# A change to a kernel

A Trainium2 kernel in raw Bass. Each change is traced through the code before it is run; then its result is given, and at the end why.

## The inputs

From the reference program:

~~~python
kernel_name = 'mk_hybrid_d1_jaxref_r8_6d8276'
~~~

The reference program's inputs, by name, type and shape:

~~~text
L0_attn_a_x: float32 [4, 1024, 256]
L0_attn_a_W_rvk: float32 [768, 256]
L0_attn_a_W_out: float32 [256, 256]
L0_attn_a_time_decay: float32 [256]
L0_attn_a_time_first: float32 [256]
L0_attn_b_wq: float32 [256, 256]
L0_attn_b_bq: float32 [256]
L0_attn_b_wk: float32 [256, 256]
L0_attn_b_bk: float32 [256]
L0_attn_b_wv: float32 [256, 256]
L0_attn_b_bv: float32 [256]
L0_attn_b_wg: float32 [256, 256]
L0_attn_b_bg: float32 [256]
L0_attn_b_wo: float32 [256, 256]
L0_attn_b_bo: float32 [256]
L0_attn_b_gn_w: float32 [256]
L0_attn_b_gn_b: float32 [256]
L0_attn_b_gamma: float32 [16]
L0_ffn_router_w: float32 [256, 64]
L0_ffn_router_bias: float32 [64]
L0_ffn_wg: float32 [64, 256, 64]
L0_ffn_wu: float32 [64, 256, 64]
L0_ffn_wd: float32 [64, 64, 256]
L0_ffn_swg: float32 [2, 256, 256]
L0_ffn_swu: float32 [2, 256, 256]
L0_ffn_swd: float32 [2, 256, 256]
~~~

## The kernel

This version passes the check below. Parts that the changes do not touch are left out, as marked.

~~~python
from contextlib import ExitStack
import concourse.bass as bass
from concourse import mybir
P = 128
F32 = mybir.dt.float32
BF16 = mybir.dt.bfloat16
I32 = mybir.dt.int32
U32 = mybir.dt.uint32
ALU = mybir.AluOpType
ACT = mybir.ActivationFunctionType
AX_X = mybir.AxisListType.X
EPS = 1e-5
# ... lines 13 to 42 left out
class Chain:
    def __init__(self, engine, sem, per_turn=0, turn=0, before=0):
        self.engine, self.sem, self.n = engine, sem, 0
        self.base = per_turn * turn + before
# ... lines 47 to 58 left out
def time_mix(nc, k, x, w_rvk, w_out, time_decay, time_first):
    B, T, C = x.shape
    TB = T // P
    CH = C // P
    N = 512
    BLK = N // P
    HALVES = B * T // N
    UNITS = HALVES * CH
    RING = 4
# ... lines 68 to 75 left out
    first = arena.take(CH)
# ... lines 77 to 102 left out
    with ExitStack() as ctx:
        sem = Sems(nc, ctx, "mix")
# ... lines 105 to 107 left out
        def sums(engine, steps, n):
            b, h, c = place(n)
            i, before = n % RING, slice(h * N, (h + 1) * N)
            engine.wait_ge(sem("pq_ready"), n + 1)
            engine.wait_ge(sem("exp1"), n + 1)
            engine.tensor_tensor(num[:, i, :], wa[:, i, :], p[:, b % 2, c, before], ALU.mult)
            steps.step(engine.tensor_tensor(wa[:, i, :], wa[:, i, :], q[:, b % 2, c, before], ALU.mult))
# ... lines 115 to 129 left out
        def _(act):
            act.dma_start(decay, time_decay.rearrange("(h p) -> p h", p=P), allow_slow_non_contiguous=True)\
                .then_inc(sem("tm"), 16)
            act.dma_start(first, time_first.rearrange("(h p) -> p h", p=P), allow_slow_non_contiguous=True)\
# ... lines 134 to 261 left out
        def _(dve):
# ... lines 263 to 270 left out
            def leads():
# ... lines 272 to 275 left out
                steps.link(dve.tensor_tensor(lead, first, decay, ALU.subtract))
# ... lines 277 to 289 left out
            def differences(n):
                _, h, c = place(n)
                before, after = slice(h * N, (h + 1) * N), slice(h * N + 1, (h + 1) * N + 1)
# ... lines 293 to 296 left out
                dve.scalar_tensor_tensor(delta[:, n % RING, :], pk[:, :], decay[:, c:c + 1], o[:, c, before],
# ... lines 298 to 316 left out
                for j in range(2):
                    dve.wait_ge(sem("op_full"), 2 * g + j + 1)
                    tiles = k.res[:, BLK * g + 2 * j:BLK * g + 2 * j + 2, :]
                    dve.tensor_tensor(tiles, tiles, banks[j][:, :].rearrange("p (j c) -> p j c", c=C), ALU.add)\
                        .then_inc(sem("op_read"), 1)
            statistics(0)
            leads()
            statistics(1)
            statistics(2)
            differences(0)
            for n in range(UNITS + 4):
                if n + 1 < UNITS:
                    differences(n + 1)
                if n % 2 == 1 and (n + 5) // 2 < HALVES:
                    statistics((n + 5) // 2)
                if n < UNITS:
                    states(n)
                if n % 2 == 1 and n >= 5:
                    add_output((n - 5) // 2)
                if 2 <= n < UNITS + 2:
                    outputs(n - 2)
                if n == UNITS - 1:
                    sums(dve, steps, n).then_inc(sem("last_sums"), 1)
            dve.wait_ge(sem("op_read"), 2 * HALVES)
class Slots:
    TAIL = 8
    NOWHERE = 32768
    def __init__(self, nc, tokens, width, experts, choices):
        self.tiles = tokens * choices // P + experts
        self.pairs = tokens * choices
        assert self.pairs <= self.NOWHERE
        self.x = [nc.dram_tensor(f"slots_x{turn}", (self.tiles * P, width + tail), F32, kind="Internal").ap()
                  for turn, tail in ((1, 0), (2, self.TAIL))]
        self.y = nc.dram_tensor("slots_y", (self.tiles * P, width), F32, kind="Internal").ap()
        self.y_of = nc.dram_tensor("pairs_y", (self.pairs, width), F32, kind="Internal").ap()
        self.expert = nc.dram_tensor("slots_expert", (self.tiles,), I32, kind="Internal").ap()
class Choices:
    def __init__(self, k, sem, ring, transfers, first=0):
        self.k, self.sem, self.ring, self.transfers, self.first = k, sem, ring, transfers, first
        self.G, self.K = ring.shape[1], ring.shape[2]
# ... lines 357 to 367 stand in the diff
            pool.indirect_dma_start(out=self.ring[:, t % self.G, i, :], in_=self.k.slots.y, out_offset=None,
                                    in_offset=bass.IndirectOffsetOnAxis(ap=self.k.slot[:, t, i:i + 1], axis=0))\
                .then_inc(self.sem(f"in{t % self.G}_{i % 2}"), 16)
    def load(self, sp, t):
        self.free(sp, t)
        rows = self.k.slots.y_of.rearrange("(t p i) d -> t p i d", p=P, i=self.K)
        sp.dma_start(self.ring[:, t % self.G], rows[t]).then_inc(self.sem(f"in{t % self.G}_0"), 16)
    def add_pair(self, dve, pair, turn, place):
        for i in range(self.K):
            self.add_part(dve, pair, turn, place, i)
    def add_part(self, dve, pair, turn, place, i):
        k = self.k
        for j in range(2):
            if i == 0:
                for parity in range(min(self.transfers, 2)):
                    transfers = self.transfers // 2 if self.transfers > 1 else 1
                    dve.wait_ge(self.sem(f"in{place + j}_{parity}"), 16 * transfers * turn + 16 * transfers)
            else:
                dve.wait_ge(self.sem("added"), 2 * self.K * (pair - self.first // 2) + 2 * i + j - 1)
            tile = one_tile(k.res, 2 * pair + j)
            weight = k.gate[:, bass.ds(2 * pair + j, 1), i:i + 1].rearrange("p o i -> p (o i)")
            dve.scalar_tensor_tensor(tile, self.ring[:, place + j, i, :], weight, tile, ALU.mult, ALU.add)\
                .then_inc(self.sem("added"), 1)
    def settled(self, dve, pairs):
        dve.wait_ge(self.sem("added"), 2 * self.K * (pairs - self.first // 2))
def experts(nc, k, phase, turn, scatters, early, sum_tiles, router_w, router_bias, w_gu, w_d, sw_gu, sw_d, out=None):
    NT, D = k.res.shape[1], k.res.shape[2]
    E = router_w.shape[1]
    F = w_d.shape[1]
    K = 4
    KH = D // P
    BLK = 4
    N = BLK * P
    NB = NT // BLK
    SH = sw_d.shape[0] // P
    NX = k.slots.tiles
    slots = k.slots
    x_slots = slots.x[scatters]
    FB = early
    FFN_LATER = range(FB, NB)
    W = x_slots.shape[1]
# ... lines 409 to 420 left out
    ends = arena.take(NB, E)
# ... lines 422 to 431 left out
    rstd = arena.take(NB, BLK)
    offset = arena.take(NB, BLK)
# ... lines 434 to 452 left out
    tile_expert_i = arena.take(2).bitcast(I32)
    sd = arena.take(SH, D)
    rw = arena.take(KH, E)
    bias = arena.take(BLK, E)
    stats = arena.take(BLK, 6)
    moments = arena.take(NB, BLK, 2)
    best = arena.take(BLK, 8)
    which = arena.take(BLK, 8).bitcast(U32)
    choices_of = arena.take(BLK, K)
    xnt += [arena.take(KH, N) for _ in range(TRING - 1)]
    sg = arena.take(2, N)
    sht = arena.take(HRING, N)
    assert arena.at <= k.ZERO_AT
    arena.at = at_experts
    XRING, XTRING, YRING, RING = (8, 2, 4, 8) if scatters else (5, 3, 4, 8)
    HTRING = 3 if scatters else 4
    xin = arena.take(XRING, 2, W)
    xt = arena.take(XTRING, 2 * KH * P)
    weights = arena.take(3, 2, KH, 2 * F)
    sig = arena.take(2, 2 * P)
    ht = arena.take(HTRING, 2 * P)
    wd_pair = arena.take(HTRING, D)
    ytile = arena.take(YRING, 2, D)
    if scatters:
        every_expert = arena.take(NX).bitcast(I32)
        hits = arena.take(4, K)
        target = arena.take(4)
        goes_to = every_expert
    elif out is None:
        assert arena.at <= k.ZERO_AT + 64
    G = 8
    if sum_tiles:
        arena.at = 0
        chosen_y = arena.take(G, K, D)
        late_sgu = arena.take(KH, 2 * SH * P)
        late_sd = arena.take(SH, D)
        late_xn = arena.take(max(len(FFN_LATER), 1), BLK, D)
        late_xnt = arena.take(2, KH * N).rearrange("p r (h n) -> p r h n", n=N)
        GRING, LATE_HRING = 3, 2 * SH
        late_sg = arena.take(GRING, N)
# ... lines 493 to 499 stand in the diff
        sem = Sems(nc, ctx, phase)
        wide = [ctx.enter_context(nc.psum_tensor(f"{phase}_wide{i}", [P, 2, N], F32)) for i in range(2)]
        narrow = [ctx.enter_context(nc.psum_tensor(f"{phase}_narrow{i}", [P, N], F32)) for i in range(4)]
        tp = narrow[0][:, :]
        down_ps = narrow[1][:, :].rearrange("p (j d) -> p j d", d=D)
        lg = narrow[2][:, 0:BLK * E].rearrange("p (j e) -> p j e", e=E)
        ranks = narrow[3][:, :].rearrange("p (j e) -> p j e", e=E)
        gate_ps = [wide[i][:, 0, :] for i in range(2)]
        up_ps = [wide[i][:, 1, :] for i in range(2)]
        def tp_of(n, h):
            return narrow[1][:, :] if n == 0 and h else tp
        handed = {"slots": sem("slots_handed"), "y": sem("y_handed")}
        def hand_over(engine, what):
            engine.sem_inc(handed[what], 1)
            engine.wait_ge(handed[what], 5)
        def route_sync(sp):
            sp.dma_start(rw, router_w.rearrange("(h p) n -> p h n", p=P)).then_inc(sem("rw"), 16)
            for j in range(BLK):
                sp.dma_start(bias[:, j, :], router_bias.rearrange("(o e) -> o e", o=1).to_broadcast([P, E]))\
                    .then_inc(sem("rw"), 16)
            sp.dma_start(sgu, sw_gu.rearrange("(h p) n -> p h n", p=P)).then_inc(sem("shared_w"), 16)
            sp.dma_start(sd, sw_d.rearrange("(j p) n -> p j n", p=P)).then_inc(sem("shared_w"), 16)
            sp.dma_start(wgu, w_gu.rearrange("(h p) e n -> p h e n", p=P)).then_inc(sem("wgu"), 16)
            def load_down(first, end):
                sp.dma_start(wd[0:F, first:end], w_d[first:end].rearrange("e f d -> f e d")).then_inc(k.wd_in, 16)
            assert XN_END % D == 0 and SGU_END % D == 0
            for n in range(NB):
                if n == NB - 2:
                    sp.wait_ge(sem("tile_expert"), 1)
                    sp.dma_start(slots.expert.rearrange("(p j) -> p j", j=2), tile_expert_i[0:NX // 2])\
                        .then_inc(sem("expert_out"), 16)
                    sp.wait_ge(sem("expert_out"), 16)
                    sp.dma_start(expert_row[0:1], slots.expert.rearrange("(o n) -> o n", o=1)).then_inc(sem("expert_in"), 16)
                if n == NB - 1:
                    sp.wait_ge(sem("gu_full"), SH * FB)
                    load_down(XN_END // D, SGU_END // D)
# ... lines 536 to 542 stand in the diff
            hand_over(sp, "slots")
        def route_tensor(pe):
            def transposes(n, h):
                pe.wait_ge(sem("xn_done"), BLK * (n + 1))
                if n:
                    pe.wait_ge(sem("tp_read"), KH * n + h)
                for j in range(BLK):
                    last = pe.transpose(tp_of(n, h)[:, j * P:(j + 1) * P], xn[:, BLK * n + j, h * P:(h + 1) * P],
                                        k.ident[:, :])
                last.then_inc(sem("tp_full"), 1)
            def logits(n):
                pe.wait_ge(sem("tp_read"), KH * (n + 1))
                if n:
                    pe.wait_ge(sem("lg_copied"), n)
                for j in range(BLK):
                    for h in range(KH):
                        last = pe.matmul(lg[:, j, :], xnt[n % TRING][:, h, j * P:(j + 1) * P], rw[:, h, :],
                                         start=h == 0, stop=h == KH - 1)
                last.then_inc(sem("lg_full"), 1)
            def rank(n):
                pe.wait_ge(sem("chosen_ready"), n + 1)
                if n:
                    pe.wait_ge(sem("ranks_read"), n)
                pe.matmul(ranks[:, 0:BLK, :], k.tri_bf[:, :], chosen[:, :], start=True, stop=False, skip_group_check=True)
                for back in range(1, BLK):
                    pe.matmul(ranks[:, back:BLK, :], k.ones_bf[:, :], chosen[:, 0:(BLK - back) * E],
                              start=False, stop=back == BLK - 1, skip_group_check=True)
                for j in range(BLK):
                    last = pe.matmul(ranks[:, BLK, :], k.ones_bf[:, :], chosen[:, j * E:(j + 1) * E],
                                     start=j == 0, stop=j == BLK - 1, skip_group_check=True)
                last.then_inc(sem("ranked"), 1)
            def gate_up(n, j):
                q = SH * n + j
                pe.wait_ge(sem("tp_read"), KH * (n + 1))
                if q >= 2:
                    pe.wait_ge(sem("sht_ready"), q - 1)
                for bank, at in ((gate_ps[q % 2], j * P), (up_ps[q % 2], (SH + j) * P)):
                    for h in range(KH):
                        last = pe.matmul(bank[:, :], sgu[:, h, at:at + P], xnt[n % TRING][:, h, :],
                                         start=h == 0, stop=h == KH - 1)
# ... lines 583 to 610 left out
            for n in range(FB):
                a = n + AHEAD
                gate_up(n, 2)
                if a < NB:
                    transposes(a, 0)
                gate_up(n, 3)
                if a < NB:
# ... lines 618 to 620 left out
                if a < NB:
# ... lines 622 to 625 left out
                if a < NB:
                    rank(a)
                down(n, 1)
            pe.wait_ge(sem("tp_full"), KH * NB)
            pe.wait_ge(sem("lg_full"), NB)
            pe.wait_ge(sem("ranked"), NB)
# ... lines 632 to 634 left out
        def route_scalar(act):
# ... lines 636 to 674 left out
            for n in range(FB):
                a = n + AHEAD
                silu(n, 2)
                if a < NB:
                    keep_transposes(a, 0)
                silu(n, 3)
                if a < NB:
                    keep_transposes(a, 1)
                if n + 1 < FB:
                    silu(n + 1, 0)
                if a < NB:
                    keep_logits(a)
                if n + 1 < FB:
                    silu(n + 1, 1)
                if a + 1 < NB:
                    normalise(a + 1)
            act.preload_act_table(ACT.Exp)
            act.wait_ge(sem("gates_shifted"), 1)
            act.activation(gate, gate, ACT.Exp).then_inc(sem("gate_exps"), 1)
            act.wait_ge(sem("xn_done"), BLK * NB)
            act.wait_ge(sem("tp_read"), KH * NB)
            act.wait_ge(sem("lg_copied"), NB)
            act.wait_ge(sem("sg_ready"), SH * FB)
            act.wait_ge(sem("gate_exps"), 1)
            hand_over(act, "slots")
        def route_gpsimd(pool):
            pool.iota(tile_no[0:NX // 2], [[P, 2]], base=0, channel_multiplier=2 * P,
                      allow_small_or_imprecise_dtypes=True).then_inc(sem("tables"), 1)
            powers = Chain(pool, sem("power_steps"))
            def power(first, end):
                pool.wait_ge(sem("var_ready"), end)
                powers.link(pool.tensor_tensor(rstd[:, first:end], rstd[:, first:end],
                                               k.minus_half[:, 0:BLK * (end - first)].rearrange("p (n j) -> p n j", j=BLK),
                                               ALU.pow))
                pool.tensor_tensor(offset[:, first:end], offset[:, first:end], rstd[:, first:end], ALU.mult)\
                    .then_inc(sem("moments_ready"), end - first)
            if scatters:
                pool.iota(xn[:, :, D + K:D + 2 * K], [[K * P, NT], [1, K]], base=-slots.NOWHERE, channel_multiplier=K,
                          allow_small_or_imprecise_dtypes=True).then_inc(sem("tables"), 1)
            power(0, 1)
            power(1, 2)
            power(2, 5)
            pool.wait_ge(k.slots_zeroed, 16 * k.ZEROINGS * (1 + scatters))
            pool.wait_ge(sem("tables"), 2 if scatters else 1)
            for n in range(NB):
                pool.wait_ge(sem("xn_done"), BLK * (n + 1))
                pool.wait_ge(sem("slots_ready"), n + 1)
# ... lines 722 to 730 stand in the diff
            hand_over(pool, "slots")
        def route_vector(dve):
            steps = Chain(dve, sem("steps"))
            def statistics(n):
                for j in range(BLK):
                    steps.step(dve.bn_stats(stats[:, j, :], k.res[:, BLK * n + j, :]))
                steps.settled()
                for j in range(BLK):
                    steps.step(dve.bn_aggr(moments[:, n, j], stats[:, j, :]))
                steps.settled()
                steps.step(dve.tensor_scalar(rstd[:, n], moments[:, n, :, 1], EPS, None, ALU.add))
                steps.link(dve.tensor_scalar(offset[:, n], moments[:, n, :, 0], -1.0, None, ALU.mult))
                dve.sem_inc(sem("var_ready"), 1)
            def normalise_first(first):
                dve.wait_ge(sem("moments_ready"), 1)
                for j in range(first, BLK):
                    dve.tensor_scalar(xn[:, j, 0:D], k.res[:, j, :], rstd[:, 0, j:j + 1], offset[:, 0, j:j + 1],
                                      ALU.mult, ALU.add).then_inc(sem("xn_done"), 1)
            def choose(n):
                hots = hot[n % LRING]
                by_choice = hots.rearrange("p (t i) e -> p t i e", i=K)
                sums = chosen.rearrange("p (t e) -> p t e", e=E)
                dve.wait_ge(sem("lg_full"), n + 1)
                steps.link(dve.tensor_tensor(biased, lg[:, :, :], bias, ALU.add))
                dve.sem_inc(sem("lg_biased"), 1)
                for j in range(BLK):
                    steps.step(dve.max(best[:, j, :], biased[:, j, :]))
                steps.settled()
                for j in range(BLK):
                    steps.step(dve.max_index(which[:, j, :], best[:, j, :], biased[:, j, :]))
                steps.settled()
                choice = xn[:, BLK * n:BLK * (n + 1), D:D + K] if scatters else choices_of
                steps.link(dve.tensor_copy(choice, which[:, :, 0:K]))
                steps.link(dve.tensor_tensor(by_choice,
                                             k.iota64[:, 0:E].unsqueeze(1).unsqueeze(1).to_broadcast([P, BLK, K, E]),
                                             choice.unsqueeze(3).to_broadcast([P, BLK, K, E]), ALU.is_equal))
                steps.link(dve.tensor_tensor(sums, by_choice[:, :, 0, :], by_choice[:, :, 1, :], ALU.add))
                for i in range(2, K):
                    steps.link(dve.tensor_tensor(sums, sums, by_choice[:, :, i, :], ALU.add))
                dve.sem_inc(sem("chosen_ready"), 1)
# ... lines 771 to 832 left out
            def name_pages():
                HALF = NX // 2
                passed = picked.rearrange("p t e -> p (t e)")[0:HALF, 0:NB * E]
# ... lines 836 to 861 left out
            for n in range(FB):
# ... lines 863 to 866 left out
                if a <= NB:
# ... lines 868 to 871 left out
                if a < NB:
# ... lines 873 to 876 left out
                if a < NB:
                    slots_of(a)
                if a == NB - 1:
                    name_pages()
            add_down(FB - 1, 1)
            steps.link(dve.tensor_reduce(gate_max, gate, AX_X, ALU.max))
            steps.link(dve.tensor_tensor(gate, gate, gate_max.unsqueeze(2).to_broadcast([P, NT, K]), ALU.subtract))
            dve.sem_inc(sem("gates_shifted"), 1)
            dve.wait_ge(sem("gate_exps"), 1)
            steps.link(dve.tensor_reduce(gate_sum, gate, AX_X, ALU.add))
            steps.link(dve.reciprocal(gate_sum, gate_sum))
            steps.link(dve.tensor_tensor(gate, gate, gate_sum.unsqueeze(2).to_broadcast([P, NT, K]), ALU.mult))
            dve.wait_ge(sem("sht_ready"), SH * FB)
            dve.wait_ge(sem("down_read"), 2 * FB)
            hand_over(dve, "slots")
        def exp_sem(name):
            return sem("exp_" + name)
        xt_ps, h_ps, y_ps = narrow[0:2], narrow[2:4], wide
        x_v = x_slots.rearrange("(s p t) d -> s p t d", p=P, t=2)
        y_v = slots.y.rearrange("(s p t) d -> s p t d", p=P, t=2)
        NP = NX // 2
        HIDDEN, DOWN = 2, 4
        Y_LANDED = 32 if scatters else 16
        assert NP % RING == 0
        def load_experts(engine, held, first):
            row = expert_row[0:1, 2 * first:2 * (first + RING)]
            _, values = nc.values_load_multi_w_load_instructions(
                row, engines=[engine], min_val=0, max_val=E - 1,
                skip_runtime_bounds_check_because="tile_expert is an index below 64 by its mask")
            for at in range(RING):
                held[first + at] = values[2 * at:2 * at + 2]
        def copy_weights(engine, expert, n, j):
            return engine.tensor_copy(weights[:, n % 3, j], wgu[:, :, bass.ds(expert, 1), :].rearrange("p h o n -> p h (o n)"))
        def down_of(expert):
            return wd[0:F, bass.ds(expert, 1), :].rearrange("p o n -> p (o n)")
        def experts_sync(sp):
            def load(n):
                if n >= XRING:
                    sp.wait_ge(exp_sem("xt_full"), n - XRING + 1)
                    if scatters:
                        sp.wait_ge(exp_sem("targets"), (n - XRING) // 2 + 1)
                sp.dma_start(xin[:, n % XRING], x_v[n]).then_inc(exp_sem(f"x_in{n % XRING}"), 16)
# ... lines 919 to 925 stand in the diff
                sp.dma_start(every_expert, slots.expert.rearrange("(o n) -> o n", o=1).to_broadcast([P, NX]))\
                    .then_inc(exp_sem("every_expert"), 16)
            for n in range(2, XRING):
                load(n)
            first, end = BLK * (NB - 1) * W // D, BLK * NB * W // D
            sp.dma_start(wd[0:F, first:end], w_d[first:end].rearrange("e f d -> f e d")).then_inc(k.wd_in, 16)
            if scatters:
                for n in range(XRING, NP):
                    load(n)
            else:
                for s in range(NP + DOWN):
                    if s + XRING < NP:
                        load(s + XRING)
                    if s >= DOWN:
                        store(s - DOWN)
            hand_over(sp, "y")
        def experts_tensor(pe):
            def transposes(n):
                pe.wait_ge(exp_sem(f"x_in{n % XRING}"), 16 * (n // XRING + 1))
                if n >= 2:
                    pe.wait_ge(exp_sem("xt_read"), n - 1)
                for j in range(2):
                    for h in range(KH):
                        last = pe.transpose(xt_ps[n % 2][:, (j * KH + h) * P:(j * KH + h + 1) * P],
                                            xin[:, n % XRING, j, h * P:(h + 1) * P], k.ident[:, :])
                last.then_inc(exp_sem("xt_full"), 1)
            def hidden(n):
                pe.wait_ge(exp_sem("weights_ready"), 2 * (n + 1))
                pe.wait_ge(exp_sem("xt_read"), n + 1)
                if n >= 2:
                    pe.wait_ge(exp_sem("ht_ready"), n - 1)
                for j in range(2):
                    for h in range(KH):
                        last = pe.matmul(h_ps[n % 2][:, j * P:(j + 1) * P], weights[:, n % 3, j, h, :],
                                         xt[:, n % XTRING, (j * KH + h) * P:(j * KH + h + 1) * P],
                                         start=h == 0, stop=h == KH - 1)
                last.then_inc(exp_sem("h_full"), 1)
            def down(n):
                pe.wait_ge(exp_sem("ht_ready"), n + 1)
                for j in range(2):
# ... lines 966 to 986 left out
            pe.wait_ge(exp_sem("y_full"), NP)
            hand_over(pe, "y")
        def experts_scalar(act):
            act.preload_act_table(ACT.Silu)
            held = {}
            load_experts(mybir.EngineType.Activation, held, 0)
            def keep_xt(n):
                act.wait_ge(exp_sem("xt_full"), n + 1)
                if n >= XTRING:
                    act.wait_ge(exp_sem("h_full"), n - XTRING + 1)
                act.activation(xt[:, n % XTRING], xt_ps[n % 2][:, :], ACT.Copy).then_inc(exp_sem("xt_read"), 1)
            def silu(n):
                act.wait_ge(exp_sem("h_full"), n + 1)
                if n >= 2:
                    act.wait_ge(exp_sem("ht_ready"), n - 1)
                act.activation(sig[F:2 * F, n % 2], h_ps[n % 2][0:F, 0:2 * P], ACT.Silu).then_inc(exp_sem("sig_ready"), 1)
            def stage_down(n):
                if n == 0:
                    act.wait_ge(k.wd_in, 16 * WD_LOADS * turn)
                if n and n % RING == 0:
                    load_experts(mybir.EngineType.Activation, held, n)
                if n >= HTRING:
                    act.wait_ge(exp_sem("y_full"), n - HTRING + 1)
                for j in range(0 if scatters else 1, 2):
                    act.activation(wd_pair[j * F:(j + 1) * F, n % HTRING, :], down_of(held[n][j]), ACT.Copy)\
                        .then_inc(exp_sem(f"wd_ready{j}"), 1)
            for s in range(NP + HIDDEN):
                if s < NP:
                    keep_xt(s)
                if s >= HIDDEN:
                    silu(s - HIDDEN)
                    stage_down(s - HIDDEN)
            act.wait_ge(exp_sem("xt_read"), NP)
            act.wait_ge(exp_sem("sig_ready"), NP)
            act.wait_ge(exp_sem("wd_ready1"), NP)
            if scatters:
                act.wait_ge(exp_sem("wd_ready0"), NP)
            hand_over(act, "y")
        def experts_gpsimd(pool):
            if scatters:
                for n in range(NP):
# ... lines 1028 to 1033 stand in the diff
                            oob_is_err=False, out_offset=bass.IndirectOffsetOnAxis(
                                ap=goes_to[:, 2 * n + j:2 * n + j + 1], axis=0))\
                            .then_inc(exp_sem(f"y_out{n % YRING}"), 16)
                hand_over(pool, "y")
                return
            held = {}
            def gate_up(n):
                if n % RING == 0:
                    load_experts(mybir.EngineType.Pool, held, n)
                if n >= 3:
                    pool.wait_ge(exp_sem("h_full"), n - 2)
                for j in range(2):
                    copy_weights(pool, held[n][j], n, j).then_inc(exp_sem("weights_ready"), 1)
            def stage_down(n):
                if n == 0:
                    pool.wait_ge(k.wd_in, 16 * WD_LOADS * turn)
                if n >= HTRING:
                    pool.wait_ge(exp_sem("y_full"), n - HTRING + 1)
                pool.tensor_copy(wd_pair[0:F, n % HTRING, :], down_of(held[n][0])).then_inc(exp_sem("wd_ready0"), 1)
            for s in range(NP + HIDDEN):
                if s < NP:
                    gate_up(s)
                if s >= HIDDEN:
                    stage_down(s - HIDDEN)
            pool.wait_ge(exp_sem("weights_ready"), 2 * NP)
            pool.wait_ge(exp_sem("wd_ready0"), NP)
            hand_over(pool, "y")
        def experts_vector(dve):
            held = {}
            steps = Chain(dve, exp_sem("target_steps"))
            def gate_up(n):
                if n % RING == 0:
                    load_experts(mybir.EngineType.DVE, held, n)
                if n >= 3:
                    dve.wait_ge(exp_sem("h_full"), n - 2)
                for j in range(2):
                    copy_weights(dve, held[n][j], n, j).then_inc(exp_sem("weights_ready"), 1)
            def find_targets(n):
                for i in range(2):
                    dve.wait_ge(exp_sem(f"x_in{(n + i) % XRING}"), 16 * ((n + i) // XRING + 1))
                tails = xin[:, n % XRING:n % XRING + 2, :, D:].rearrange("p s t d -> p (s t) d")
# ... lines 1075 to 1089 left out
            def keep_y(n):
                dve.wait_ge(exp_sem("y_full"), n + 1)
                if n >= YRING:
                    dve.wait_ge(exp_sem(f"y_out{n % YRING}"), Y_LANDED * (n // YRING))
                dve.tensor_copy(ytile[:, n % YRING], y_ps[n % 2][:, :, 0:D]).then_inc(exp_sem("y_kept"), 1)
# ... lines 1095 to 1118 left out
        choices = Choices(k, sum_sem, chosen_y, 1 if scatters else K)
# ... lines 1120 to 1122 left out
        def sum_sync(sp):
# ... lines 1124 to 1126 left out
            if scatters:
                for place in range(YRING):
                    sp.wait_ge(exp_sem(f"y_out{place}"), Y_LANDED * NP // YRING)
                for t in range(sum_tiles):
                    choices.load(sp, t)
            if out is not None:
                view = out.rearrange("b (t p) c -> p (b t) c", p=P)
                for n in range(NB):
# ... lines 1135 to 1137 left out
                sp.wait_ge(sum_sem("stored"), 16 * NB)
# ... lines 1139 to 1189 left out
            def normalise(m):
                n = FB + m
                for j in range(BLK):
                    last = act.activation(late_xn[:, m, j, :], k.res[:, BLK * n + j, :], ACT.Identity,
                                          bias=offset[:, n, j:j + 1], scale=rstd[:, n, j:j + 1])
                last.then_inc(sum_sem("xn_done"), 1)
            def keep_transposes(m, h):
                act.wait_ge(sum_sem("tp_full"), KH * m + h + 1)
                if m >= 2:
                    act.wait_ge(sum_sem("gu_full"), SH * (m - 1))
                act.activation(late_xnt[:, m % 2, h, :], tp[:, :], ACT.Copy).then_inc(sum_sem("tp_read"), 1)
            def silu(q):
                act.wait_ge(sum_sem("gu_full"), q + 1)
                if q >= GRING:
                    act.wait_ge(sum_sem("sht_ready"), q - GRING + 1)
                act.activation(late_sg[:, q % GRING, :], late_gate_ps[q % GRING][:, :], ACT.Silu).then_inc(sum_sem("sg_ready"), 1)
            normalise(0)
            for m in range(1, LATE):
                if m <= 2:
                    keep_transposes(m - 1, 0)
                    keep_transposes(m - 1, 1)
                normalise(m)
            if LATE <= 2:
                keep_transposes(LATE - 1, 0)
                keep_transposes(LATE - 1, 1)
            for q in range(SH):
                silu(q)
            for m in range(LATE):
                if m + 1 < LATE:
                    silu(SH * (m + 1))
                    silu(SH * (m + 1) + 1)
                if m + 2 < LATE:
                    keep_transposes(m + 2, 0)
                if m + 1 < LATE:
                    silu(SH * (m + 1) + 2)
                    silu(SH * (m + 1) + 3)
                if m + 2 < LATE:
                    keep_transposes(m + 2, 1)
        def sum_gpsimd(pool):
            if not scatters:
# ... lines 1230 to 1236 stand in the diff
                if q >= LATE_HRING:
                    dve.wait_ge(sum_sem("down_full"), 2 * ((q - LATE_HRING) // SH + 1))
                dve.tensor_tensor(late_sht[:, q % LATE_HRING, :], late_sg[:, q % GRING, :], late_up_ps[q % GRING][:, :], ALU.mult)\
                    .then_inc(sum_sem("sht_ready"), 1)
            def add_choices(pair):
                if pair >= PAIRS * FB:
                    dve.wait_ge(sum_sem("down_read"), pair - PAIRS * FB + 1)
                choices.add_pair(dve, pair, 2 * pair // G, 2 * pair % G)
            def add_down(m, half):
                dve.wait_ge(sum_sem("down_full"), 2 * m + half + 1)
                at = BLK * (FB + m) + 2 * half
                tiles = k.res[:, at:at + 2, :]
                dve.tensor_tensor(tiles, tiles, down_ps[:, :, :], ALU.add).then_inc(sum_sem("down_read"), 1)
            assert FB == 6 and PAIRS == 2
            if scatters:
                for pair in range(SUMMED):
                    add_choices(pair)
                    if 1 <= pair <= SH * LATE:
                        multiply(pair - 1)
                    if pair == 6:
                        add_down(0, 0)
                    if 9 <= pair <= 11:
                        add_down((pair - 8) // 2, (pair - 8) % 2)
            else:
                assert SUMMED == 4
                add_choices(0)
                multiply(0)
                multiply(1)
                add_choices(1)
                for q in range(2, 6):
                    multiply(q)
                add_choices(2)
                add_down(0, 0)
                multiply(6)
                multiply(7)
                add_choices(3)
                add_down(0, 1)
                for half in range(2):
                    add_down(1, half)
        block = ctx.enter_context(nc.Block())
# ... lines 1277 to 1301 left out
def retention(nc, k, w_qk, w_vg, w_o, b_q, b_k, b_vg, b_o, gn_w, gn_b, gamma, batches, zeroes):
    B = batches
    NT, D = k.res.shape[1], k.res.shape[2]
    TB = NT // B
# ... lines 1306 to 1310 left out
    BLK = 4
    N = BLK * P
# ... lines 1313 to 1349 left out
    W = 3 * P + 1
# ... lines 1351 to 1365 left out
    with ExitStack() as ctx:
        sem = Sems(nc, ctx, "ret")
        choices = Choices(k, sem, chosen_y, k.gate.shape[2], first=TB)
# ... lines 1369 to 1381 left out
        def tp_project(b, h, first):
            return h if first else H + TP_TURN * (b - 1) + TB + h
# ... lines 1384 to 1395 left out
        def _(sp):
# ... lines 1397 to 1427 left out
            for pair in range(TB // 2, PAIRS) if zeroes else ():
                sp.wait_ge(sem("added"), 2 * choices.K * (pair + 1 - TB // 2))
# ... lines 1430 to 1432 left out
        def _(pe):
            def transpose_x(b, h, first=False):
                pe.wait_ge(sem("tp_read"), tp_project(b, h, first) + 1)
# ... lines 1436 to 1527 left out
            for h in range(H):
                transpose_x(0, h, first=True)
# ... lines 1530 to 1557 left out
        def _(act):
# ... lines 1559 to 1567 left out
            def copy_xt(b, h, first=False):
                act.wait_ge(sem("tp_full"), tp_project(b, h, first) + 1)
# ... lines 1570 to 1572 left out
                act.wait_ge(sem("tp_read"), tp_project(b, h, first) + 2)
# ... lines 1574 to 1612 left out
            for h in range(H):
                normalise(0, h)
                copy_xt(0, h, first=True)
# ... lines 1616 to 1645 left out
        def _(pool):
            thirds = values.rearrange("p t g (s d) -> p (t g) s d", d=DH)
            pool.memset(thirds[:, :, 1, :], 0.0).then_inc(sem("values_cleared"), 1)
            pool.memset(blocks, 1.0).then_inc(sem("blocks"), 1)
            pool.memset(reverse, 0.0).then_inc(sem("reverse"), 1)
            pool.wait_ge(sem("reverse"), 1)
            pool.affine_select(out=reverse, in_=reverse, compare_op=ALU.not_equal, fill=1.0, base=1 - P,
                               pattern=[[1, P]], channel_multiplier=1).then_inc(sem("reverse"), 1)
            pool.wait_ge(sem("blocks"), 1)
            cells = blocks.rearrange("p (a b) -> p a b", b=DH)
            pool.affine_select(out=cells, in_=cells, compare_op=ALU.is_ge, fill=0.0, base=0,
                               pattern=[[-DH, HC], [0, DH]], channel_multiplier=1).then_inc(sem("blocks"), 1)
            pool.wait_ge(sem("blocks"), 2)
            pool.affine_select(out=cells, in_=cells, compare_op=ALU.is_ge, fill=0.0, base=DH - 1,
                               pattern=[[DH, HC], [0, DH]], channel_multiplier=-1).then_inc(sem("blocks"), 1)
            powers_made = Chain(pool, sem("power_steps"))
            def layernorm_power(n):
                pool.wait_ge(sem("var_ready"), n + 1)
                powers_made.link(pool.tensor_tensor(rstd, rstd, k.minus_half[:, 0:BLK], ALU.pow))
                pool.tensor_tensor(offset, offset, rstd, ALU.mult).then_inc(sem("rstd_ready"), 1)
            def decay_k(b, h):
                pool.wait_ge(sem("pjt_read"), pjt_project(b, h) + 2 * CH)
                for c in range(CH):
                    k4 = kt[:, c, h * N:(h + 1) * N].rearrange("p (j n) -> p j n", n=P)
                    s4 = kst[:, c, h * N:(h + 1) * N].rearrange("p (j n) -> p j n", n=P)
                    pool.tensor_tensor(s4, k4, k_decay[:, c, :].unsqueeze(1).to_broadcast([P, BLK, P]), ALU.mult)\
                        .then_inc(sem("kst_ready"), 1)
            def decay_q(b, h):
                pool.wait_ge(sem("pjt_read"), pjt_project(b, h) + CH)
                for c in range(CH):
                    q4 = qst[:, c, h * N:(h + 1) * N].rearrange("p (j n) -> p j n", n=P)
                    pool.tensor_tensor(q4, q4, q_decay[:, c, :].unsqueeze(1).to_broadcast([P, BLK, P]), ALU.mult)\
                        .then_inc(sem("qst_ready"), 1)
            def add_output_bias(b):
                pool.wait_ge(sem("choices_added"), b + 1)
                tiles = k.res[:, bass.ds(TB * b, TB), :]
                pool.tensor_tensor(tiles, tiles, bias_o.unsqueeze(1).to_broadcast([P, TB, D]), ALU.add)\
                    .then_inc(sem("bias_added"), 1)
            def group_power(b):
                pool.wait_ge(sem("group_var"), b + 1)
                pool.tensor_tensor(group_scale, group_scale, k.minus_half[:, 0:CH], ALU.pow)\
                    .then_inc(sem("group_rstd"), 1)
            layernorm_power(0)
# ... lines 1689 to 1695 stand in the diff
            decay_q(0, 0)
            gather(1, [2, 3])
            decay_k(0, 1)
            decay_q(0, 1)
            pool.wait_ge(sem("blocks"), 3)
            pool.wait_ge(sem("w_o"), 16 * LOADS)
            add_output_bias(0)
            layernorm_power(H)
            gather(1, [4, 5, 6])
            for b in range(B - 1):
                more = b + 2 < B
                gather(b + 1, [7])
                if more:
                    gather(b + 2, range(5))
                layernorm_power(H * (b + 1) + 1)
                decay_k(b + 1, 0)
                add_output_bias(b + 1)
                if more:
                    gather(b + 2, [5])
                    layernorm_power(H * (b + 2))
                group_power(b)
                if more:
                    gather(b + 2, [6])
                pool.wait_ge(sem("gated"), CH * (b + 1))
                decay_q(b + 1, 0)
                decay_k(b + 1, 1)
                decay_q(b + 1, 1)
            group_power(B - 1)
        @block.vector
        def _(dve):
            dve.sem_inc(sem("tp_read"), 1)
            dve.sem_inc(sem("rt_read"), 1)
            dve.sem_inc(sem("up_read"), 1)
            dve.sem_inc(sem("pjv_read"), 2)
            def statistics(b, h, first=False):
                if not first:
                    choices.settled(dve, TB // 2 * b + BLK // 2 * (h + 1))
                if not first or h:
                    dve.wait_ge(sem("xn_ready"), TB * b + BLK * h)
                steps = Chain(dve, sem("ln_steps"), (2 * BLK + 2) * H, b, (2 * BLK + 2) * h)
# ... lines 1736 to 1746 left out
            def add_choices(b, pair):
                choices.add_pair(dve, TB // 2 * b + pair, TB // G * (b - 1) + 2 * pair // G, 2 * pair % G)
# ... lines 1749 to 1825 left out
            statistics(0, 0, first=True)
# ... lines 1827 to 1846 left out
            statistics(0, 1, first=True)
# ... lines 1848 to 1941 left out
def kernel(**inputs):
# ... lines 1943 to 1947 left out
    D = g[a + "x"].shape[-1]
# ... lines 1949 to 1980 left out
~~~

## The check

Each version is built for the chip and then run in the instruction-level simulator with its race detector on. The run must end, and the outputs must be finite and agree with the reference within bounds. A version can fail by a data race, a semaphore race, a deadlock, NaN or inf, wrong values, a read of memory that it has not written, or a refusal by the build. The simulator fills memory that was never written with NaN and refuses most reads of bytes that still belong to an earlier tile. The race detector takes semaphore waits and drains, with what follows from them, as order. Queue order serves between TensorE's matmuls and transposes, except in the row-tile case below; on another engine it does not order a compute instruction's write after an earlier compute instruction's read, whatever the distance. It also counts as data races, when nothing orders them, two engines on one PSUM bank and 32-partition quadrant, reads included; two matmuls from different row tiles of one tiling mode into one bank and quadrant; and two Pool instructions in which different Q7 cores both read or both write the same 16 partitions, the cores being counted from each operand's start partition. A wait on an engine's compute instruction covers its earlier compute instructions. Most reads of SBUF or PSUM bytes last written under another tensor's name are refused, padding included.

## Change 1, to the kernel above

~~~diff
--- before.py
+++ after.py
@@ -357,11 +357,11 @@
     def free(self, engine, t):
         if t - self.first >= self.G:
             engine.wait_ge(self.sem("added"), 2 * self.K * ((t - self.first - self.G) // 2 + 1))
-    def gather(self, pool, t, apart=False):
+    def gather(self, pool, t, under_way):
         self.free(pool, t)
         for i in range(self.K):
-            before = self.K * (t - self.first) + i - 2
-            if apart and before >= 0:
+            before = self.K * (t - self.first) + i - under_way
+            if before >= 0:
                 turn, place = divmod(before // self.K, self.G)
                 pool.wait_ge(self.sem(f"in{(self.first + place) % self.G}_{i % 2}"),
                              16 * (self.K // 2 * turn + before % self.K // 2 + 1))
@@ -493,7 +493,8 @@
         late_sht = arena.take(LATE_HRING, N)
         assert arena.at <= E * D + 2 * KH * E * F
     AHEAD = 3
-    LANDED = 16 * BLK * K
+    UNDER_WAY = 2
+    LANDED = 16 * BLK * K // UNDER_WAY
     WD_LOADS = NB + 2
     assert 1 <= FB < NB - AHEAD + 2
     with ExitStack() as ctx:
@@ -536,7 +537,8 @@
                     sp.wait_ge(sem("picks_done"), NB)
                     load_down(SGU_END // D, E)
                 if n < NB - 1:
-                    sp.wait_ge(sem(f"landed{n}"), LANDED)
+                    for nth in range(UNDER_WAY):
+                        sp.wait_ge(sem(f"landed{nth}"), LANDED * (n + 1))
                     load_down(BLK * n * W // D, BLK * (n + 1) * W // D)
             sp.wait_ge(sem("expert_in"), 16)
             sp.wait_ge(sem("wgu"), 16)
@@ -722,9 +724,12 @@
                 for j in range(BLK):
                     t = BLK * n + j
                     for i in range(K):
+                        nth = K * t + i
+                        if nth >= UNDER_WAY:
+                            pool.wait_ge(sem(f"landed{nth % UNDER_WAY}"), 16 * (nth // UNDER_WAY))
                         pool.indirect_dma_start(out=x_slots, in_=xn[:, t, :], in_offset=None,
                                                 out_offset=bass.IndirectOffsetOnAxis(ap=slot[:, t, i:i + 1], axis=0))\
-                            .then_inc(sem(f"landed{n}"), 16)
+                            .then_inc(sem(f"landed{nth % UNDER_WAY}"), 16)
                 if n == 1:
                     power(5, 8)
             pool.wait_ge(sem("moments_ready"), NB)
@@ -919,7 +924,8 @@
             def store(n):
                 sp.wait_ge(exp_sem("y_kept"), n + 1)
                 sp.dma_start(y_v[n], ytile[:, n % YRING]).then_inc(exp_sem(f"y_out{n % YRING}"), 16)
-            sp.wait_ge(sem(f"landed{NB - 1}"), LANDED)
+            for nth in range(UNDER_WAY):
+                sp.wait_ge(sem(f"landed{nth}"), LANDED * NB)
             load(0)
             load(1)
             if scatters:
@@ -1028,6 +1034,8 @@
                     if n % 2 == 0:
                         pool.wait_ge(exp_sem("targets"), n // 2 + 1)
                     pool.wait_ge(exp_sem("y_kept"), n + 1)
+                    if n >= 2:
+                        pool.wait_ge(exp_sem(f"y_out{(n - 2) % YRING}"), Y_LANDED * ((n - 2) // YRING + 1))
                     for j in range(2):
                         pool.indirect_dma_start(
                             out=slots.y_of, in_=ytile[:, n % YRING, j, :], in_offset=None, bounds_check=slots.pairs - 1,
@@ -1230,7 +1238,7 @@
                 for place in range(YRING):
                     pool.wait_ge(exp_sem(f"y_out{place}"), Y_LANDED * NP // YRING)
                 for t in range(sum_tiles):
-                    choices.gather(pool, t)
+                    choices.gather(pool, t, UNDER_WAY)
         def sum_vector(dve):
             def multiply(q):
                 dve.wait_ge(sum_sem("sg_ready"), q + 1)
@@ -1689,7 +1697,7 @@
             layernorm_power(1)
             def gather(b, tiles):
                 for t in tiles:
-                    choices.gather(pool, TB * b + t, apart=True)
+                    choices.gather(pool, TB * b + t, 2)
             gather(1, [0, 1])
             pool.wait_ge(sem("decay"), 16 * 4 * CH)
             decay_k(0, 0)
~~~

### Trace

1. Hunks in order.
 - `gather` takes `under_way` instead of `apart`. The constant 2 becomes the argument and the wait is taken whenever `before >= 0`. It touches `in{slot}_{parity}`.
 - `UNDER_WAY = 2` is added and `LANDED = 16 * BLK * K // UNDER_WAY`.
 - SP in `route_sync` waits on both `landed0` and `landed1` at `LANDED * (n + 1)` before loading into `wd`.
 - Pool in `route_gpsimd` waits before each scatter from the third on, and increments `landed{nth % 2}`.
 - `experts_sync` waits on both at `LANDED * NB`.
 - `experts_gpsimd` adds a wait on `y_out{(n-2) % YRING}`.
 - `sum_gpsimd` passes `UNDER_WAY`; the `retention` caller passes 2.

2. Constants. K = 4 and BLK = 4. `power(5, 8)` closes the powers that `pool.wait_ge(sem("moments_ready"), NB)` counts, so NB = 8. LANDED = 16*4*4//2 = 128. Each n issues 16 scatters, 8 on each semaphore, giving 8*16 = 128 per semaphore per n. The division is exact.

3. Do the scatters wait for the right predecessor? `nth = K * t + i`, with t = 4n + j.
 - nth 0 and 1 take no wait.
 - nth 2 waits `landed0 >= 16`, which nth 0 supplies. nth 3 waits `landed1 >= 16`, from nth 1.
 - nth 17 (n = 1, t = 4, i = 1) waits `landed1 >= 128`. Odd numbers 1 to 15 are eight DMAs, 128.
 - nth 127, the last, waits `landed1 >= 16*63 = 1008`. Odd numbers 1 to 125 are 63 DMAs.
 Each wait names exactly the total of all earlier increments on that semaphore, so at most one DMA is in flight on each.

4. Can partial completions of two DMAs blend into one threshold? The Trainium skill, in its DMA page, warns that two DMAs sharing a semaphore can satisfy a wait early, because each contributes sixteen separate increments. Here nth + 2 is issued only after `landed` holds the full total through nth. SP's wait at 128*(n+1) is therefore met only by DMA 16n+14 on `landed0` and 16n+15 on `landed1`; the next increments come behind Pool's wait for the same value. No different increment can meet it.

5. Does SP's `load_down` overwrite `xn` that a scatter still reads? For n = 0 it waits for 128 on both: scatters 0 to 15, tiles 0 to 3. For n = 3 it waits for 512 on both: 64 scatters, tiles 0 to 15. For n = 6 it waits for 896 on both: 112 scatters, tiles 0 to 27. The range `BLK * n * W // D` to `BLK * (n + 1) * W // D` is unchanged and belongs to the tiles of group n. In `experts_sync` the wait is 1024 on each, all 128 scatters, before `load(0)` reads `x_slots` and before the last piece of `wd` is written. Both orders are held by explicit waits on both halves.

6. Can Pool's new stops produce a cycle in the routing? A scatter already issued needs nothing more from any engine, so the predecessor's count always arrives. At n = 1 Pool issues scatter 31 after `landed1 >= 240` and then runs `power(5, 8)`; that is later in time but depends on no one who needs it first. `xn_done` and `slots_ready` are waited for in the same places as before. SP's waits on `landed` ask only for scatters of group n, and at n = 6 its `tile_expert` wait precedes the landed wait as before; Pool's progress does not need SP in this loop. No cycle appears.

7. Final values: 1024 per `landed` semaphore. With scatters, `y_out` reaches 32*96/4 = 768 (NX = 128 + 64 = 192 tiles, taking P = 128, 32 tiles and E = 64 from the bounds text), so 1024 is the new highest of `landed` and `y_out`. The Trainium skill does not state a ceiling near it. The number of names per phase falls from eight to two, and both are asked for through `sem(...)` as the old formatted names were. `Sems` itself is among the left-out lines.

8. `gather` in the sum phase: `first` = 0 and transfers = K, used only under `if not scatters`.
 - t = 0, i = 0 and 1: `before` is -2 and -1, no wait.
 - t = 0, i = 2: `before` = 0, `in0_0 >= 16`, supplied by i = 0.
 - t = 1, i = 0: `before` = 2, turn 0, place 0, `in0_0 >= 16*(0 + 1 + 1) = 32`, supplied by i = 0 and 2.
 - t = 7, i = 3: `before` = 29, place 7, remainder 1, `in7_1 >= 16`, supplied by t = 7, i = 1.
 `SUMMED == 4` on that branch covers 8 tiles with G = 8, so `free` never waits. If more turns ran, the next turn adds 16*2, which matches two increments per parity per turn. The parity `i % 2` agrees with `before % 2` because 2 and K are even.
 DVE's `add_part` waits for 32 on each parity, which is still the total of the gathers for that tile. Pool never waits for DVE here, so the added waits cannot stall against it.

9. `retention`: the old `apart=True` with the constant 2 is identical to passing 2. `first` = TB and the tiles come in rising order, so every threshold is as it was. Both printed callers match the new signature, and `gather` has no default that an old call could rely on.

10. `experts_gpsimd`: n = 2 waits `y_out0 >= 32`, met by the two scatters of n = 0. n = 6 waits `y_out0 >= 64`, from n = 0 and n = 4. n = 95 waits slot 93 % 4 = 1 at 32*(23 + 1) = 768, from all 24 uses of slot 1 through n = 93. Two DMAs of one n share the semaphore, but the threshold is their full sum, and the next use of the slot is n + 4, issued later than the wait at n + 2. `keep_y` asks for 32*(n // 4) at n >= 4, which remains exact. `Y_LANDED` is 32 in this branch, defined in the enclosing function. DVE's `y_kept` for n needs only `y_out` of n - 4, already issued, so there is no cycle.

11. Scope and legality: `UNDER_WAY` stands at function level in `experts`, ahead of every nested user. The added instructions are waits only, with no new operands, tiles or space, and each wait used a semaphore its own DMA increments.

12. Weighing: the riskiest new access is SP's `load_down` into `wd` over `xn`, now guarded by cumulative counts on two shared semaphores. `pool.wait_ge(sem(f"landed{nth % UNDER_WAY}"), 16 * (nth // UNDER_WAY))` makes those counts exact. No fault was followed to a failure; the small remainder is the unseen semaphore helper. The forecast is that the version passes.

Verdict before the run: it passes the check (chance of passing: 94 in 100).

### Result

The version passed the check.

## Why change 1 passed

A near version failed with a semaphore race:

~~~text
SemaphoreRace: Pool (I-6466) waits for semaphore $109 moe1_landed0 >= 16, which can be met by Pool (I-6460) (incremented it to 16) and also by Pool (I-6463) (incremented it to 32): on hardware the wait may pass after either.
~~~

From that version to this one:

~~~diff
--- before.py
+++ after.py
@@ -494,6 +494,6 @@
         assert arena.at <= E * D + 2 * KH * E * F
     AHEAD = 3
-    LANDED = 16 * BLK * K
     UNDER_WAY = 2
+    LANDED = 16 * BLK * K // UNDER_WAY
     WD_LOADS = NB + 2
     assert 1 <= FB < NB - AHEAD + 2
@@ -538,5 +538,6 @@
                     load_down(SGU_END // D, E)
                 if n < NB - 1:
-                    sp.wait_ge(sem(f"landed{n}"), LANDED)
+                    for nth in range(UNDER_WAY):
+                        sp.wait_ge(sem(f"landed{nth}"), LANDED * (n + 1))
                     load_down(BLK * n * W // D, BLK * (n + 1) * W // D)
             sp.wait_ge(sem("expert_in"), 16)
@@ -724,10 +725,10 @@
                     t = BLK * n + j
                     for i in range(K):
-                        before = K * t + i - UNDER_WAY
-                        if before >= 0:
-                            pool.wait_ge(sem(f"landed{before // (BLK * K)}"), 16 * (before % (BLK * K) + 1))
+                        nth = K * t + i
+                        if nth >= UNDER_WAY:
+                            pool.wait_ge(sem(f"landed{nth % UNDER_WAY}"), 16 * (nth // UNDER_WAY))
                         pool.indirect_dma_start(out=x_slots, in_=xn[:, t, :], in_offset=None,
                                                 out_offset=bass.IndirectOffsetOnAxis(ap=slot[:, t, i:i + 1], axis=0))\
-                            .then_inc(sem(f"landed{n}"), 16)
+                            .then_inc(sem(f"landed{nth % UNDER_WAY}"), 16)
                 if n == 1:
                     power(5, 8)
@@ -924,5 +925,6 @@
                 sp.wait_ge(exp_sem("y_kept"), n + 1)
                 sp.dma_start(y_v[n], ytile[:, n % YRING]).then_inc(exp_sem(f"y_out{n % YRING}"), 16)
-            sp.wait_ge(sem(f"landed{NB - 1}"), LANDED)
+            for nth in range(UNDER_WAY):
+                sp.wait_ge(sem(f"landed{nth}"), LANDED * NB)
             load(0)
             load(1)
~~~

The riskiest place is the scatter loop, where Pool waits for scatter `nth - 2` while scatter `nth - 1` may still be in flight. `pool.wait_ge(sem(f"landed{nth % UNDER_WAY}"), 16 * (nth // UNDER_WAY))` stays exact because the outstanding neighbour increments the other semaphore. For nth = 2 the wait is `landed0 >= 16`. Only scatter 0 has incremented `landed0`, scatter 1 goes to `landed1`, and scatter 2 is issued after the wait.

The near version sent all 16 scatters of a group to `landed{n}`. Its wait `moe1_landed0 >= 16` could be met by I-6460 or by I-6463. They brought it to 16 and 32, so they are scatters 0 and 1, and I-6466 is the wait before scatter 2. The lines that differ are the increment's name, the threshold, the halved `LANDED`, and SP's waits, which now ask both semaphores for `LANDED * (n + 1)` and finally for `LANDED * NB`, 1024 each.

The deciding rule is that a wait must be reachable only through the transfers it is meant for, and not also through another one in flight whose increment is ordered neither after the wait nor after the increments it counts. The message states it for the checker. The DMA page of the Trainium skill gives the chip's reason: up to 16 engines finish independently, so two DMAs on one semaphore can fill a count early, and each in-flight slot needs its own. The chip was not run.

The trace in hindsight. Steps 3 and 4 decided it: one scatter in flight per semaphore, each threshold the full total of those before it. The recount agrees: nth 17 waits for 128, nth 127 for 1008, and SP's waits run from 128 through 512 and 896 to 1024. The last clause of step 11 is loose: in `experts_gpsimd` the wait before the scatters of n names `y_out{(n - 2) % YRING}`, which the awaited DMAs increment and the ones behind the wait do not. Step 5 takes the layout of `xn` under `wd` partly from left-out arena lines. Step 6 takes the supply of `var_ready` before `power(5, 8)` from left-out Vector lines. Step 7 leans on the unseen `Sems`, and its comparison of highest counts leaves `k.ZEROINGS` unprinted. Step 8 relies on `sum_tiles` being 8, which `SUMMED == 4` suggests. The pass settles for the checker that the two names build, that the larger counts are accepted, and that no cycle arises.

To carry over. When a change lets several DMAs be under way and waits for an older one, check that no DMA beyond those the wait counts in full can be in flight on the semaphore being waited on, unless its increment is ordered after theirs, and that every consumer's total is recounted for each of the new semaphores.
